# A change to a kernel

A Trainium2 kernel in raw Bass. Each change is traced through the code before it is run; then its result is given, and at the end why.

## The inputs

The reference program's inputs, by name, type and shape:

~~~text
x: float32 [16, 56, 128]
ctx_512: float32 [16, 1500, 64]
L0_xattn_ln1_g: float32 [128]
L0_xattn_ln1_b: float32 [128]
L0_xattn_ln2_g: float32 [128]
L0_xattn_ln2_b: float32 [128]
L0_xattn_a1_wq: float32 [16, 128, 32]
L0_xattn_a1_wk: float32 [16, 128, 32]
L0_xattn_a1_wv: float32 [16, 128, 32]
L0_xattn_a1_li1_w: float32 [512, 128]
L0_xattn_a1_li1_b: float32 [128]
L0_xattn_a1_lnx_g: float32 [128]
L0_xattn_a1_lnx_b: float32 [128]
L0_xattn_a1_lny_g: float32 [128]
L0_xattn_a1_lny_b: float32 [128]
L0_xattn_a1_ln3_g: float32 [128]
L0_xattn_a1_ln3_b: float32 [128]
L0_xattn_a1_li2_w: float32 [128, 512]
L0_xattn_a1_li2_b: float32 [512]
L0_xattn_a1_li3_w: float32 [512, 128]
L0_xattn_a1_li3_b: float32 [128]
L0_xattn_a2_wq: float32 [16, 128, 32]
L0_xattn_a2_wk: float32 [16, 64, 32]
L0_xattn_a2_wv: float32 [16, 64, 32]
L0_xattn_a2_li1_w: float32 [512, 128]
L0_xattn_a2_li1_b: float32 [128]
L0_xattn_a2_lnx_g: float32 [128]
L0_xattn_a2_lnx_b: float32 [128]
L0_xattn_a2_lny_g: float32 [64]
L0_xattn_a2_lny_b: float32 [64]
L0_xattn_a2_ln3_g: float32 [128]
L0_xattn_a2_ln3_b: float32 [128]
L0_xattn_a2_li2_w: float32 [128, 512]
L0_xattn_a2_li2_b: float32 [512]
L0_xattn_a2_li3_w: float32 [512, 128]
L0_xattn_a2_li3_b: float32 [128]
L0_ffn_w_gate: float32 [8, 128]
L0_ffn_W1: float32 [8, 128, 512]
L0_ffn_b1: float32 [8, 512]
L0_ffn_W2: float32 [8, 512, 128]
L0_ffn_b2: float32 [8, 128]
L1_xattn_Wq: float32 [128, 128]
L1_xattn_bq: float32 [128]
L1_xattn_Wk: float32 [64, 128]
L1_xattn_bk: float32 [128]
L1_xattn_Wv: float32 [64, 128]
L1_xattn_bv: float32 [128]
L1_xattn_Wo: float32 [128, 128]
L1_xattn_bo: float32 [128]
L1_ffn_Wg: float32 [128, 8]
L1_ffn_bg: float32 [8]
L1_ffn_W1: float32 [8, 128, 512]
L1_ffn_b1: float32 [8, 512]
L1_ffn_W2: float32 [8, 512, 128]
L1_ffn_b2: float32 [8, 128]
~~~

## The kernel

This version passes the check below. Parts that the changes do not touch are left out, as marked.

~~~python
from contextlib import ExitStack
import concourse.bass as bass
from concourse import mybir
F32 = mybir.dt.float32
F32R = mybir.dt.float32r
ALU = mybir.AluOpType
ACT = mybir.ActivationFunctionType
AX = mybir.AxisListType
NB, SQ, CH = 16, 56, 128
NTOK = NB * SQ
TP = 112
NT = NTOK // TP
CTX_C = 64
NE, HID = 8, 512
NF = HID // 128
EPS = 1e-5
class Kit:
    def __init__(self, nc, ctx):
        self.nc, self.ctx = nc, ctx
        self.shared_sems, self.chains = {}, {}
    def sb(self, name, shape, dt=F32):
        return self.ctx.enter_context(self.nc.sbuf_tensor(name, shape, dt))
    def sem(self, name):
        return self.ctx.enter_context(self.nc.semaphore(name))
    def shared(self, name, adds):
        if name not in self.shared_sems:
            self.shared_sems[name] = [self.sem(name), 0]
        sem, base = self.shared_sems[name]
        self.shared_sems[name][1] += adds
        return sem, base
# ... lines 31 to 34 left out
class Chain:
    def __init__(self, eng, sem, n=0, record=None):
        self.eng, self.sem, self.n, self.record = eng, sem, n, record
    def then(self, ins):
        self.n += 1
        if self.record is not None:
            self.record[1] = self.n
        ins.then_inc(self.sem, 1)
        self.eng.wait_ge(self.sem, self.n)
# ... lines 44 to 47 left out
def layer_norm(nc, K, name, X, XA, outs=(), affine=None, prefetch=None):
# ... lines 49 to 53 left out
    xa_ready, xa0 = K.shared("ln_xa", 4)
# ... lines 55 to 57 left out
    def copy_out(eng, out, half, bank):
        dst, gain, bias = out
        src, d = K.ps[:, bank + half, 0:448], dst[:, 448 * half:448 * half + 448]
# ... lines 61 to 66 left out
    with nc.Block() as block:
# ... lines 68 to 72 left out
        def _(dve):
            for half in range(2):
# ... lines 75 to 83 left out
                nc.vector.tensor_scalar(rstd[0:TP, 0, t], mv[0:TP, t, 1], EPS, None, ALU.add).then_inc(var_ready, 1)
# ... lines 85 to 91 left out
            if affine is not None:
                dst, gain, bias = affine
                for half in range(2):
                    t = slice(HT * half, HT * half + HT)
                    dve.wait_ge(xa_ready, xa0 + 2 * half + 2)
                    nc.vector.tensor_tensor(dst[0:TP, t, :], XA[0:TP, t, :], over_tiles(gain, HT),
                                            ALU.mult).then_inc(gain_done, 1)
# ... lines 99 to 106 left out
        def _(pool):
            for half in range(2):
                t = slice(HT * half, HT * half + HT)
                pool.wait_ge(var_ready, var0 + half + 1)
                nc.gpsimd.tensor_tensor(rstd[0:TP, 1, t], rstd[0:TP, 0, t], K.mhalf12[0:TP, 0:HT],
                                        ALU.pow).then_inc(rstd_ready, 1)
                pool.wait_ge(rstd_ready, rstd0 + half + 1)
        if outs:
            @block.tensor
            def _(pe):
                for o in range(len(outs)):
                    for n in range(NT):
                        if o == 0 and n % 2 == 0:
                            pe.wait_ge(xa_ready, xa0 + n // 2 + 1)
# ... lines 121 to 129 left out
def fold_query_weights(nc, K, name, WQ, WK, nchunk, mask, M, WQT, WKM, bq=None, qbias=None):
# ... lines 131 to 133 left out
    qb_ready = K.sem(f"{name}_qb") if bq is not None else None
    with nc.Block() as block:
        @block.tensor
        def _(pe):
# ... lines 138 to 152 left out
            if bq is not None:
# ... lines 154 to 159 left out
        def _(dve):
            o = K.chain(dve, "fold_chain")
            for c in range(nchunk):
# ... lines 163 to 166 left out
                o.then(nc.vector.tensor_copy(K.wkt[:, :], K.ps[:, 0, 128:192]))
                nc.vector.tensor_tensor(WKM[:, :, :], over_tiles(K.wkt[:, :], nh),
                                        mask.unsqueeze(2).broadcast_to([128, nh, 64]),
                                        ALU.mult).then_inc(wkm_ready, 1)
                dve.wait_ge(wkm_ready, c + 1)
                dve.wait_ge(m_ready, c + 1)
                for b in range(max(1, nh * 64 // 512)):
                    w = min(512, nh * 64)
                    k = w // 64
                    for half in range(2):
                        last = nc.vector.tensor_copy(
                            M[:, nh * c + k * b:nh * c + k * b + k, 64 * half:64 * half + 64],
                            K.ps[:, 1 + b, 0:w].rearrange("p (h c) -> p h c", h=k))
                last.then_inc(m_copied, 1)
# ... lines 181 to 191 stand in the diff
            for W, src in ((WQ, xT), (WK, yT)):
                for c in range(4):
                    for half in range(2):
                        if k >= 8:
                            pe.wait_ge(proj_copied, k - 7)
                        nc.tensor.matmul(K.ps[:, k % 8, 0:448], W[:, 128 * c:128 * c + 128],
                                         src[:, 448 * half:448 * half + 448],
# ... lines 199 to 201 left out
        def _(act):
            for k in range(16):
                dst, c, half = (qT, kT)[k // 8], k % 8 // 2, k % 2
# ... lines 205 to 215 left out
    def wait_from_second(eng, sem, p, value):
        if not isinstance(p, int) or value > 0:
# ... lines 218 to 227 left out
    with nc.Block() as block:
        @block.gpsimd
        def _(pool):
            def emit(p, par, lag, cur):
                if cur:
                    e = E[par][0:120, :, 0:SQ]
                    pool.wait_ge(sum_done, p + 1)
                    nc.gpsimd.tensor_tensor(e, e, over_tiles(K.mask[0:120, :], H), ALU.mult).then_inc(mask_done, 1)
# ... lines 236 to 281 left out
        def _(dve):
# ... lines 283 to 291 left out
            def emit(p, par, lag, cur):
# ... lines 293 to 298 left out
                if lag:
# ... lines 300 to 302 left out
                    nc.vector.tensor_tensor(before, before, SM[0:120, :].unsqueeze(2).broadcast_to([120, H, SQ]),
                                            ALU.mult).then_inc(norm_done, 1)
                if cur:
# ... lines 306 to 308 left out
                    nc.vector.tensor_reduce(mx, sc, axis=AX.X, op=ALU.max).then_inc(mx_done, 1)
                    dve.wait_ge(mx_done, p + 1)
                    wait_from_second(dve, tr_done, p, 2 * p - 2)
                    nc.vector.tensor_tensor(E[par][0:120, :, 0:SQ].rearrange("p (b h) t -> p b h t", b=2), sc,
                                            mx.unsqueeze(3).broadcast_to([120, 2, 8, SQ]),
                                            ALU.subtract).then_inc(sub_done, 1)
                    if not isinstance(p, int) or p + 1 < NT:
                        slices(p + 1)
                if cur:
# ... lines 318 to 320 left out
                    nc.vector.tensor_reduce(SM[0:120, :], E[par][0:120, :, 0:SQ], axis=AX.X,
                                            op=ALU.add).then_inc(sum_done, 1)
                    dve.wait_ge(sum_done, p + 1)
                    nc.vector.reciprocal(SM[0:120, :], SM[0:120, :]).then_inc(rec_done, 1)
# ... lines 325 to 327 left out
        def _(act):
            def emit(p, par, lag, cur):
                if lag:
                    wait_from_second(act, o_done, p, 2 * p - 2)
                    for u in range(2):
                        act.wait_ge(v_done, 2 * p - 1 + u)
                        nc.scalar.copy(VS[0:120, u, :], K.ps[0:120, (6, 2)[u], 0:512]).then_inc(v_copied, 1)
                if cur:
                    act.wait_ge(sub_done, p + 1)
                    nc.scalar.activation(E[par][0:120, :, 0:SQ], E[par][0:120, :, 0:SQ], ACT.Exp,
                                         scale=scale).then_inc(ex_done, 1)
# ... lines 339 to 349 left out
def normalise_attention(nc, K, name, Zall, oT, sel, vbias, zt, rzt, prefetch=None):
# ... lines 351 to 363 left out
    with nc.Block() as block:
# ... lines 365 to 377 left out
        def _(pe):
            pe.wait_ge(rec_done, k0 + 1)
            nc.tensor.transpose(K.ps[0:112, 0, 0:128], Zall[:, :], K.ident[:, :]).then_inc(zt_done, 1)
# ... lines 381 to 391 left out
        def _(dve):
            nc.vector.reciprocal(Zall[:, :], Zall[:, :]).then_inc(rec_done, 1)
# ... lines 394 to 400 left out
            nc.vector.tensor_tensor(RL, rz, RH.bitcast(F32), ALU.subtract).then_inc(rl_done, 1)
            for k in range(2 * nchunk):
# ... lines 403 to 405 left out
                nc.vector.tensor_tensor(oT[:, c, cols], oT[:, c, cols], K.ps[:, 1 + k % 2, 0:448],
                                        ALU.mult).then_inc(bc_used, 1)
                if vbias is not None:
                    dve.wait_ge(bc_used, bc0 + k + 1)
                    nc.vector.tensor_scalar(oT[:, c, cols], oT[:, c, cols], vbias, None, ALU.add)
def project_and_add(nc, K, name, dst, terms, bias, srcT, W):
# ... lines 412 to 414 left out
    with nc.Block() as block:
        @block.gpsimd
        def _(pool):
            o = Chain(pool, base_done, base0)
            o.then(nc.gpsimd.tensor_tensor(dst[0:TP, :, :], terms[0][0:TP, :, :], over_tiles(bias), ALU.add))
            for t in terms[1:]:
                o.then(nc.gpsimd.tensor_tensor(dst[0:TP, :, :], dst[0:TP, :, :], t[0:TP, :, :], ALU.add))
        @block.tensor
        def _(pe):
            for n in range(NT):
                for c in range(nchunk):
                    last = nc.tensor.matmul(K.ps[0:TP, n // 4, 128 * (n % 4):128 * (n % 4) + 128],
                                            srcT[:, c, TP * n:TP * n + TP], W[:, c, :],
# ... lines 428 to 430 left out
        @block.vector
        def _(dve):
            dve.wait_ge(base_done, base0 + len(terms))
            for half in range(2):
# ... lines 435 to 443 stand in the diff
                f, half = k % NF, k // NF
                nc.tensor.matmul(K.ps[:, k, 0:448], W[:, 128 * f:128 * f + 128],
                                 xT[:, 448 * half:448 * half + 448], start=True, stop=True).then_inc(h_done, 1)
        @block.scalar
        def _(act):
            for k in range(2 * NF):
                f, half = k % NF, k // NF
                act.wait_ge(h_done, h0 + k + 1)
                nc.scalar.activation(hT[:, f, 448 * half:448 * half + 448], K.ps[:, k, 0:448], ACT.Gelu,
                                     bias=bias[:, f:f + 1])
class ExpertLoader:
    def __init__(self, nc, W1_dram, W2_dram, Wb1, Wb2, w1_loaded, w2_loaded):
        self.W1, self.W2, self.Wb1, self.Wb2 = W1_dram, W2_dram, Wb1, Wb2
        self.w1_loaded, self.w2_loaded = w1_loaded, w2_loaded
    def first(self, sp, e, u):
        sp.dma_start(self.Wb1[:, u, :], self.W1[bass.ds(e, 1), :, :].rearrange("e c h -> (e c) h")
                     ).then_inc(self.w1_loaded[u], 16)
    def second(self, sp, e, u):
        sp.dma_start(self.Wb2[:, u, :, :], self.W2[bass.ds(e, 1), :, :].rearrange("e (f p) d -> (e p) f d", p=128)
                     ).then_inc(self.w2_loaded[u], 16)
def mixture(nc, K, name, X, xT, gate_w, gate_b, top, b1c, b2, load, Wb1, Wb2, hT, bufs):
    G, G2, EQ, SMALL, CW, CWT = bufs
# ... lines 466 to 473 left out
    XH, XL = K.YH[:, 0, 0:NTOK], K.YH[:, 1, 0:NTOK]
    W1H = K.YL[:, 0, 0:2 * HID].rearrange("p (u h) -> p u h", u=2)
    W1L = K.YL[:, 1, 0:2 * HID].rearrange("p (u h) -> p u h", u=2)
# ... lines 477 to 501 left out
    def dve_token_parts(dve):
        nc.vector.tensor_copy(XH, xT[:, :]).then_inc(xh_done, 1)
        dve.wait_ge(xh_done, k0 + 1)
        nc.vector.tensor_tensor(XL, xT[:, :], XH.bitcast(F32), ALU.subtract)
    def dve_gates(dve):
# ... lines 507 to 523 left out
        nc.vector.tensor_tensor(g, g, bc(0), ALU.subtract).then_inc(sub_done, 1)
# ... lines 525 to 531 left out
        else:
# ... lines 533 to 535 left out
            nc.vector.tensor_tensor(cw, cw, g, ALU.mult).then_inc(cw_done, 1)
# ... lines 537 to 545 left out
    with nc.Block() as block:
# ... lines 547 to 556 left out
        def _(pe):
# ... lines 558 to 568 left out
            def output(t, v):
                u, half = divmod(v, 2)
                pe.wait_ge(g_done, 16 * t + 4 * v + 4)
                if half == 0:
                    pe.wait_ge(load.w2_loaded[u], 16 * t + 16)
# ... lines 574 to 595 left out
        def _(act):
            def turn(t):
                for v in range(UNITS):
# ... lines 599 to 603 left out
                    for f in range(NF):
                        act.wait_ge(h_done, 16 * t + 4 * v + f + 1)
                        nc.scalar.activation(hT[:, v % 2, f, :], K.ps[:, f, 0:448], ACT.Gelu,
                                             bias=B1S[:, u, f:f + 1]).then_inc(g_done, 1)
# ... lines 608 to 613 left out
        def _(dve):
# ... lines 615 to 617 left out
            def columns(t, u):
# ... lines 619 to 624 left out
                dve.wait_ge(load.w1_loaded[u], 16 * t + 16)
                nc.vector.tensor_copy(W1H[:, u, :], Wb1[:, u, :]).then_inc(wh_done, 1)
                dve.wait_ge(wh_done, 2 * t + u + 1)
                nc.vector.tensor_tensor(W1L[:, u, :], Wb1[:, u, :], W1H[:, u, :].bitcast(F32),
                                        ALU.subtract).then_inc(split_done, 1)
            def turn(t, last_turn=False):
                for v in range(UNITS):
# ... lines 632 to 641 left out
                    for i in range(4):
                        n = 4 * half + i
                        last = nc.vector.scalar_tensor_tensor(
                            X[0:TP, n, :], K.ps[0:TP, 4 + v % 2, 128 * i:128 * i + 128],
                            CWS[0:TP, u, n:n + 1], X[0:TP, n, :], ALU.mult, ALU.add)
# ... lines 647 to 656 left out
BLOCKS = 7
# ... lines 658 to 660 left out
TT = 125
NTT = 12
GC = GT * TT
# ... lines 664 to 671 left out
def misc_at(m, lag, nxt):
    if m in (1, 2, 3):
        return ("y", 0, m - 1)
    if m in (8, 9, 10) and nxt:
        return ("y", 1, m - 8)
    if m in Q_STEPS and nxt:
        return ("q", 0, Q_STEPS.index(m))
# ... lines 679 to 698 stand in the diff
    sc_done = sem("sc_done")
    mxp_done, mx_done = sem("mxp_done"), sem("mx_done")
    ex_shared, ex_done = sem("ex_shared"), sem("ex_done")
    tr_done = sem("tr_done")
    cp = [sem(f"cp{g}") for g in range(GROUPS)]
# ... lines 704 to 710 stand in the diff
            emit(p, True, True, True)
        emit(7, True, True, False)
        emit(8, True, False, False)
    def pe_free_t_bank(pe, p, m, g, misc, lag, cur, nxt):
# ... lines 715 to 721 left out
        before = misc_at(m - 1, lag, nxt) if g == 0 and m > 0 and cur else None
# ... lines 723 to 736 left out
    def pe_y_transposes(beta, par, g, bank):
        for j in range(GT):
            last = nc.tensor.transpose(ps[:, bank, TT * j:TT * j + TT], yt[:, par, GT * g + j, :],
                                       ident[0:TT, 0:TT])
        last.then_inc(yT_done, 1)
    def pe_q(p_next, k, bank):
        for h in range(4):
            last = nc.tensor.matmul(ps[:, bank, 112 * h:112 * h + 112], M[:, 4 * k + h, :],
                                    xT[:, bass.ds(112 * p_next, 112)], start=True, stop=True)
        last.then_inc(q_done, 1)
    def pe_o(bank):
        for h in range(16):
            if nchunk == 4:
                j, c, first, final = h % 4, h // 4, True, True
            else:
                j, c, first, final = h // 4, 0, h % 4 == 0, h % 4 == 3
# ... lines 753 to 775 left out
    def pe_pair(pe):
        def emit(p, lag, cur, nxt):
            for m in range(STEPS if cur else BLOCKS):
                par, i = divmod(m, BLOCKS)
                n = 14 * p + m
                for g in range(GROUPS):
# ... lines 782 to 791 left out
                    if g == 2:
                        misc = misc_at(m, lag, nxt)
                        if misc and (cur or misc[0] == "o"):
# ... lines 795 to 797 left out
                            if kind == "y":
                                beta = 2 * p + 1 + mp
                                if with_ln:
                                    pe.wait_ge(yn_done, beta + 1)
                                else:
                                    pe.wait_ge(y_loaded[(1 + mp) % 2], 16 * (beta - (1 + mp) % 2) + 32)
# ... lines 804 to 809 left out
                    if cur:
                        if i == 0 and g == 0:
                            pe.wait_ge(ql_done, 2 * p + par + 1)
                            pe.wait_ge(yl_done, 2 * p + par + 1)
# ... lines 814 to 831 left out
    def copy_group(eng, copy, p, m, g, lag):
        slot = 3 * m + g
        n2 = 14 * p + m - 2
        par, i = divmod((m - 2) % STEPS, BLOCKS)
# ... lines 836 to 840 left out
        copy(PT[0:TT, par, GT * g:GT * g + GT, 128 * i:128 * i + 128],
             ps[0:TT, t_bank(slot), :].rearrange("p (j c) -> p j c", j=GT)).then_inc(cp[g], 1)
    def act_pair(act):
        def emit(p, lag, cur, nxt):
            for m in range(STEPS if cur else BLOCKS):
# ... lines 846 to 849 left out
                if (cur and m >= 1) or (lag and m == 0):
# ... lines 851 to 856 left out
                    nc.scalar.activation(P[:, pm % 2, 2 * GC:3 * GC], ps[:, 2, 0:GC], ACT.Exp,
                                         bias=NM[:, pm:pm + 1], scale=scale,
                                         accum_out=ZP[:, pm, 0:1]).then_inc(ex_shared, 1)
                    b = (pm % 2) * 3
                    nc.scalar.activation(P[:, pm % 2, 0:2 * GC].rearrange("p (a b) -> p a b", a=2),
                                         ps[:, b:b + 2, 0:GC], ACT.Exp, bias=NM[:, pm:pm + 1],
                                         scale=scale, accum_out=ZP[:, pm, 1:2]).then_inc(ex_done, 1)
# ... lines 864 to 866 left out
                if misc and (cur or misc[0] == "o"):
# ... lines 868 to 873 left out
                    elif kind == "o":
                        act.wait_ge(o_done, p)
                        nc.scalar.copy(oT[:, :, bass.ds(112 * (p - 1), 112)],
# ... lines 877 to 886 left out
    def act_y_copy(act, beta, k, bank, first):
        act.wait_ge(yT_done, 3 * beta + k + 1)
        if not first:
            act.wait_ge(yl_done, beta)
        nc.scalar.copy(YF[:, GC * k:GC * k + GC], ps[:, bank, 0:GC]).then_inc(yT_copied, 1)
    def act_q_copy(act, p, k, bank, first):
        act.wait_ge(q_done, 4 * p + k + 1)
        if not first:
# ... lines 895 to 897 left out
    def dve_q_copy(dve, p, k, bank, first):
        dve.wait_ge(q_done, 4 * p + k + 1)
        if not first:
            dve.wait_ge(ql_done, 2 * p)
        nc.vector.tensor_tensor(QF[:, 4 * k:4 * k + 4, :],
                                ps[:, bank, 0:448].rearrange("p (h t) -> p h t", h=4),
                                qbias[:, 4 * k:4 * k + 4].unsqueeze(2).broadcast_to([128, 4, 112]),
                                ALU.add).then_inc(q_copied, 1)
# ... lines 906 to 909 left out
        nc.vector.tensor_copy(Q[:, par, :].rearrange("p (h s) -> p h s", h=16),
                              QF[:, :, 56 * par:56 * par + 56]).then_inc(qh_done, 1)
    def dve_y_high(dve, beta, par, old):
        dve.wait_ge(yT_copied, 3 * beta + 3)
# ... lines 914 to 929 stand in the diff
                par, i = divmod(m, BLOCKS)
                n = 14 * p + m
                if cur and m == 0:
                    dve_q_high(dve, p, 1, lag)
                if nxt and m == 12:
                    dve_q_high(dve, p + 1, 0, True)
                if cur and m == 4:
                    dve_y_high(dve, 2 * p + 1, 1, lag)
# ... lines 938 to 946 stand in the diff
                    b = (m % 2) * 3
                    dve.wait_ge(sc_done, 3 * n + 2)
                    nc.vector.tensor_reduce(MP[:, m, 0:1], ps[:, b:b + 2, 0:GC], axis=AX.XY, op=ALU.max)
                    dve.wait_ge(sc_done, 3 * n + 3)
                    nc.vector.tensor_reduce(MP[:, m, 1:2], ps[:, 2, 0:GC], axis=AX.X,
                                            op=ALU.max).then_inc(mxp_done, 1)
                    dve.wait_ge(mxp_done, n + 1)
                    nc.vector.tensor_scalar(NM[:, m:m + 1], MP[:, m, 0:1], MP[:, m, 1:2], -scale,
                                            ALU.max, ALU.mult).then_inc(mx_done, 1)
                misc = misc_at(m, lag, nxt)
# ... lines 957 to 969 stand in the diff
            o.pool.wait_ge(sc_done, 21 * (beta - 1))
        nc.gpsimd.tensor_tensor(YL[:, par, :], YF[:, :], YH[:, par, :].bitcast(F32),
                                ALU.subtract).then_inc(yl_done, 1)
        o.pool.wait_ge(yl_done, beta + 1)
    def pool_q_low(o, beta, p, par):
        o.pool.wait_ge(qh_done, beta + 1)
        nc.gpsimd.tensor_tensor(Q[64:128, par, :].rearrange("p (h s) -> p h s", h=16),
                                QF[64:128, :, 56 * par:56 * par + 56],
                                Q[64:128, par, :].rearrange("p (h s) -> p h s", h=16).bitcast(F32),
                                ALU.subtract).then_inc(ql_done, 1)
        o.pool.wait_ge(ql_done, beta + 1)
    def pool_yv(o, beta, par, old):
        if with_ln:
            o.pool.wait_ge(yn_done, beta + 1)
        else:
            o.pool.wait_ge(y_loaded[par], 16 * (beta - par) + 32)
        if old:
            o.pool.wait_ge(pv_done, 2 * beta - 2)
        nc.gpsimd.tensor_tensor(yv[:, par, :, :], yt[:, par, :, 0:64], K.zero_bc, ALU.add).then_inc(yv_done, 1)
        o.pool.wait_ge(yv_done, beta + 1)
    def pool_z(o, beta, par):
        o.pool.wait_ge(ex_done, 7 * beta + 7)
# ... lines 992 to 1031 stand in the diff
                    pool_q_low(o, beta + 1, p, 1)
                if cur:
                    pool_yv(o, beta, par, lag)
# ... lines 1035 to 1047 stand in the diff
        @block.sync
        def _(sp):
# ... lines 1050 to 1061 stand in the diff
                    if with_ln:
                        sp.wait_ge(yn_done, k - 1)
                    else:
                        sp.wait_ge(yv_done, k - 1)
                        sp.wait_ge(yT_done, 3 * k - 3)
                    load(k, par)
        @block.tensor
        def _(pe):
# ... lines 1070 to 1073 left out
            if with_ln:
                pe.wait_ge(yn_done, 1)
            else:
                pe.wait_ge(y_loaded[0], 32)
# ... lines 1078 to 1086 left out
        def _(act):
            if qbias is None:
                for k in range(4):
                    act_q_copy(act, 0, k, 5 + k % 2, True)
            for g in range(3):
                act_y_copy(act, 0, g, 5 + g % 2, True)
            for_pairs(act, act_pair(act))
        @block.vector
        def _(dve):
# ... lines 1096 to 1122 stand in the diff
    o.then(nc.gpsimd.memset(t, 1.0))
    o.then(nc.gpsimd.affine_select(t, t, pattern=[[1, width]], compare_op=ALU.is_ge, fill=0.0,
                                   base=0, channel_multiplier=-group))
    o.then(nc.gpsimd.affine_select(t, t, pattern=[[-1, width]], compare_op=ALU.is_ge, fill=0.0,
                                   base=group - 1, channel_multiplier=group))
def group_mask(pool_order, nc, t, heads, group):
    o = pool_order
    o.then(nc.gpsimd.memset(t, 1.0))
    o.then(nc.gpsimd.affine_select(t, t, pattern=[[-group, heads]], compare_op=ALU.is_ge, fill=0.0,
                                   base=0, channel_multiplier=1))
    o.then(nc.gpsimd.affine_select(t, t, pattern=[[group, heads]], compare_op=ALU.is_ge, fill=0.0,
                                   base=group - 1, channel_multiplier=-1))
class Arena:
    def __init__(self, flat):
        self.flat, self.at = flat, 0
# ... lines 1138 to 1152 left out
def build(nc, d, out, K):
    xin = d["x"].rearrange("b s c -> (b s) c")
    yout = out.rearrange("b s c -> (b s) c")
    K.ps = K.ctx.enter_context(nc.psum_tensor("ps", [128, 8, 512], F32))
    arena = K.sb("arena", [128, 2 * NTT * 896])
    K.PT = arena[:, :].rearrange("p (u j c) -> p u j c", u=2, j=NTT)
    K.P = K.sb("P", [128, 2, NTT * TT])
    K.YH, K.YL = K.sb("YH", [128, 2, NTT * TT], F32R), K.sb("YL", [128, 2, NTT * TT], F32R)
    K.YF = K.sb("YF", [128, NTT * TT])
    K.yt = K.sb("yt", [TT, 2, NTT, 128])
    K.yv, K.yraw = K.sb("yv", [TT, 2, NTT, 64]), K.sb("yraw", [TT, 2, NTT, 64])
    K.QF, K.Q = K.sb("QF", [128, 16, TP]), K.sb("Q", [128, 2, 16 * SQ], F32R)
    K.U = K.sb("U", [128, 16, TP])
    K.NM, K.MP, K.ZP = K.sb("NM", [128, STEPS]), K.sb("MP", [128, STEPS, 2]), K.sb("ZP", [128, STEPS, 2])
    K.LNS = K.sb("LNS", [128, 2, 3, NTT])
    K.b1s, K.cws = K.sb("b1s", [128, 2, NF]), K.sb("cws", [TP, 2, NT])
    K.ln_stats, K.ln_mv = K.sb("ln_stats", [TP, NT, 6]), K.sb("ln_mv", [TP, NT, 2])
    K.ln_rstd = K.sb("ln_rstd", [TP, 2, NT])
    X = K.sb("X", [TP, NT, CH])
    xnT = K.sb("xnT", [128, NTOK])
    oT = K.sb("oT", [128, 4, NTOK])
    Zall = K.sb("Zall", [128, BLOCKS * NB])
    M = K.sb("M", [128, 16, 128])
    wv = K.sb("wv", [128, 16, 32])
    qbias = K.sb("qbias", [128, 16])
    K.ident = K.sb("ident", [128, 128])
    K.mhalf12, inv64 = K.sb("mhalf12", [128, NTT]), K.sb("inv64", [TT, NTT])
    eps12, zero = K.sb("eps12", [TT, NTT]), K.sb("zero", [TT, 1])
    K.inv64, K.eps12 = inv64[:, :], eps12[:, :]
    K.zero_bc = zero[:, :].unsqueeze(2).broadcast_to([TT, NTT, CTX_C])
    K.expert_m8 = K.sb("expert_m8", [TP, NT, NE])
    hm0, hm1 = K.sb("hm0", [128, 4]), K.sb("hm1", [128, 16])
    lny = K.sb("lny", [TT, 2, CTX_C])
# ... lines 1186 to 1195 left out
    def col(v):
        a, b = at[v]
        return cols[:, a:b]
    K.z_dram = nc.dram_tensor("z_scratch", [BLOCKS * NB, 128], F32).ap()
    A = Arena(arena)
# ... lines 1201 to 1203 left out
    qT, kT = A.take(4, NTOK + 8), A.take(4, NTOK)
    hT = arena[:, qT_at:qT_at + NF * NTOK].rearrange("p (f t) -> p f t", f=NF)
    a1 = {k: A.take(512) for k in ("wq", "wk", "wv")}
    li1, li2, li3 = A.take(4, CH), A.take(HID), A.take(NF, CH)
    QS, KS, YS, VS = A.take(4, CH), A.take(4, 2, 4 * SQ), A.take(2, CH), A.take(2, 512)
    E, AT, MX, SM = A.take(16, 64), A.take(8, 120), A.take(16), A.take(16)
    E2 = arena[:, NT * CH:NT * CH + 16 * 64].rearrange("p (h s) -> p h s", h=16)
    K.wkt = A.take(CTX_C)
# ... lines 1212 to 1216 left out
    K.mask = mask
    A1, A2 = "L0_xattn_a1_", "L0_xattn_a2_"
    x_loaded, rows_loaded, vecs_loaded = K.sem("x_loaded"), K.sem("rows_loaded"), K.sem("vecs_loaded")
    a1_loaded, a2_loaded = K.sem("a1_loaded"), K.sem("a2_loaded")
    const_step = K.sem("const_step")
    cols_done = K.sem("cols_done")
    def bcast(v, n=TP):
        return v.unsqueeze(0).broadcast_to([n, v.shape[0]])
# ... lines 1225 to 1228 left out
    def load_vectors(sp):
        for v in VECS:
            sp.dma_start(stage[at[v][0]:at[v][1], :], d[v].unsqueeze(0)).then_inc(vecs_loaded, 16)
        for v, n in MATS:
            src = d[v]
            if len(src.shape) == 1:
                src = src.rearrange("(f p) -> f p", p=128)
            elif src.shape[1] == HID:
                src = src.rearrange("e (f p) -> (e f) p", p=128)
            sp.dma_start(stage[at[v][0]:at[v][1], :], src).then_inc(vecs_loaded, 16)
        sp.wait_ge(rows_loaded, 32)
    def load_a1(sp):
        for k in ("wq", "wk", "wv"):
            sp.dma_start(heads_of(a1[k]), by_head(d[A1 + k])).then_inc(a1_loaded, 16)
        sp.dma_start(li1, d[A1 + "li1_w"].rearrange("(c p) o -> p c o", p=128)).then_inc(a1_loaded, 16)
        sp.dma_start(li2, d[A1 + "li2_w"]).then_inc(a1_loaded, 16)
        sp.dma_start(li3, d[A1 + "li3_w"].rearrange("(c p) o -> p c o", p=128)).then_inc(a1_loaded, 16)
        sp.wait_ge(vecs_loaded, 16 * (len(VECS) + len(MATS)))
    def load_a2(sp):
# ... lines 1248 to 1260 stand in the diff
            sp.dma_start(X[:, :, :], row_tiles(xin)).then_inc(x_loaded, 16)
            for k in ("ln1_g", "ln1_b"):
                sp.dma_start(rows[k], bcast(d["L0_xattn_" + k])).then_inc(rows_loaded, 16)
            sp.wait_ge(x_loaded, 16)
        @block.vector
        def _(dve):
            nc.vector.memset(K.mhalf12[:, :], -0.5)
            nc.vector.memset(inv64[:, :], 1.0 / CTX_C)
            nc.vector.memset(eps12[:, :], EPS)
            nc.vector.memset(zero[:, :], 0.0)
            nc.vector.memset(QS, 0.0)
            nc.vector.memset(KS, 0.0)
            nc.vector.memset(YS, 0.0)
            nc.vector.memset(E, 0.0)
            nc.vector.memset(E2, 0.0)
            nc.vector.memset(qT[:, :, NTOK:NTOK + 8], 0.0)
# ... lines 1277 to 1279 left out
        def _(pool):
            o = Chain(pool, const_step)
            o.then(nc.gpsimd.memset(K.ident[:, :], 1.0))
            o.then(nc.gpsimd.affine_select(K.ident[:, :], K.ident[:, :], pattern=[[-1, 128]],
                                           compare_op=ALU.is_equal, fill=0.0, base=0, channel_multiplier=1))
            for t, base in ((mask, 0), (mask_b, 64)):
                o.then(nc.gpsimd.memset(t, 1.0))
                o.then(nc.gpsimd.affine_select(t, t, pattern=[[1, SQ]], compare_op=ALU.is_gt, fill=0.0,
                                               base=base, channel_multiplier=-1))
            o.then(nc.gpsimd.affine_select(mask_b, mask_b, pattern=[[0, SQ]], compare_op=ALU.is_ge, fill=0.0,
                                           base=-64, channel_multiplier=1))
# ... lines 1291 to 1296 stand in the diff
    with nc.Block() as block:
        @block.tensor
        def _(pe):
            nc.tensor.transpose(K.ps[:, 0, 0:ncols], stage[0:ncols, :], K.ident[0:ncols, 0:ncols]
                                ).then_inc(cols_done, 1)
        @block.vector
        def _(dve):
            dve.wait_ge(cols_done, 1)
            nc.vector.tensor_copy(cols[:, :], K.ps[:, 0, 0:ncols])
    layer_norm(nc, K, "ln_xy", X, XA,
# ... lines 1307 to 1323 stand in the diff
    li1, li2, li3 = B.take(4, CH), B.take(HID), B.take(NF, CH)
    li1_b, li3_b = B.take(CH, parts=TP), B.take(CH, parts=TP)
    zt, rzt = B.take(CH), B.take(16, SQ)
    sel = B.take(4, CH)
# ... lines 1328 to 1339 left out
    def load_post(sp):
        for dst, src in ((li1, d[A2 + "li1_w"].rearrange("(c p) o -> p c o", p=128)),
                         (li1_b, bcast(d[A2 + "li1_b"])), (li3_b, bcast(d[A2 + "li3_b"])),
                         (li2, d[A2 + "li2_w"]),
                         (li3, d[A2 + "li3_w"].rearrange("(c p) o -> p c o", p=128)),
                         (XI[0:TP, :, :], row_tiles(xin))):
            sp.dma_start(dst, src).then_inc(post_loaded, 16)
        sp.wait_ge(post_loaded, 96)
    selector("sel0", 4, 32)
    normalise_attention(nc, K, "nrm0", Zall, oT, sel, None, zt, rzt, prefetch=load_post)
    project_and_add(nc, K, "xa0_out", XO, [X], li1_b, oT, li1)
    layer_norm(nc, K, "ln3b", XO, XA, outs=[(xnT, col(A2 + "ln3_g"), col(A2 + "ln3_b"))])
    hidden_layer(nc, K, "ff2", xnT, li2, col(A2 + "li2_b"), hT)
    project_and_add(nc, K, "ff2_out", X, [X, XO, XI], li3_b, hT, li3)
# ... lines 1354 to 1356 left out
    def load_m0(sp):
        sp.dma_start(b2, d["L0_ffn_b2"]).then_inc(m0_small, 16)
        for u in range(2):
            load0.first(sp, u, u)
            load0.second(sp, u, u)
        sp.wait_ge(m0_small, 16)
    layer_norm(nc, K, "ln_m0", X, XA, outs=[(xnT, None, None)], prefetch=load_m0)
    mixture(nc, K, "moe0", X, xnT, col("L0_ffn_w_gate"), None, 2, col("L0_ffn_b1"), b2, load0,
            Wb1, Wb2, hM, moe)
    l1_loaded, wv_zero = K.sem("l1_loaded"), K.sem("wv_zero")
    with nc.Block() as block:
        @block.vector
        def _(dve):
            nc.vector.memset(wv[:, :, :], 0.0).then_inc(wv_zero, 1)
        @block.sync
        def _(sp):
# ... lines 1373 to 1375 left out
            src = d["L1_xattn_Wv"].rearrange("c (a j k) -> c a j k", j=4, k=8)
            dst = wv[:, :, :].rearrange("p (a j) k -> p a j k", j=4)
            for half in range(2):
                for j in range(4):
                    sp.dma_start(dst[64 * half:64 * half + 64, :, j, 8 * j:8 * j + 8], src[:, :, j, :]
                                 ).then_inc(l1_loaded, 16)
    layer_norm(nc, K, "ln_x3", X, XA, outs=[(xnT, None, None)], prefetch=lambda sp: sp.wait_ge(l1_loaded, 160))
# ... lines 1383 to 1389 stand in the diff
        sp.dma_start(li1_b, bcast(d["L1_xattn_bo"])).then_inc(wo_loaded, 16)
        sp.wait_ge(wo_loaded, 32)
    selector("sel1", 1, 8)
    normalise_attention(nc, K, "nrm1", Zall, oT1, sel, col("L1_xattn_bv"), zt, rzt, prefetch=load_wo)
    project_and_add(nc, K, "xa1_out", X, [X], li1_b, oT1, Wo)
# ... lines 1395 to 1397 left out
    def load_m1(sp):
        sp.dma_start(b2, d["L1_ffn_b2"]).then_inc(m1_small, 16)
        sp.dma_start(gw, d["L1_ffn_Wg"]).then_inc(m1_small, 16)
        sp.dma_start(bg, bcast(d["L1_ffn_bg"])).then_inc(m1_small, 16)
        for u in range(2):
            load1.first(sp, u, u)
            load1.second(sp, u, u)
        sp.wait_ge(m1_small, small0 + 48)
    layer_norm(nc, K, "ln_m1", X, XA, outs=[(xnT, None, None)], prefetch=load_m1)
    mixture(nc, K, "moe1", X, xnT, gw, bg, 1, col("L1_ffn_b1"), b2, load1, Wb1, Wb2, hM, moe)
    out_stored = K.sem("out_stored")
    with nc.Block() as block:
        @block.sync
        def _(sp):
            sp.dma_start(row_tiles(yout), X[:, :, :]).then_inc(out_stored, 16)
# ... lines 1413 to 1428 left out
~~~

## The check

Each version is built for the chip and then run in the instruction-level simulator with its race detector on. The run must end, and the outputs must be finite and agree with the reference within bounds. A version can fail by a data race, a semaphore race, a deadlock, NaN or inf, wrong values, a read of memory that it has not written, or a refusal by the build. The simulator fills memory that was never written with NaN and refuses most reads of bytes that still belong to an earlier tile.

## Change 1, to the kernel above

~~~diff
--- before.py
+++ after.py
@@ -181,11 +181,14 @@
             if bq is not None:
                 dve.wait_ge(qb_ready, 1)
                 nc.vector.tensor_copy(qbias[:, :], K.ps[:, 3, 0:16])
-def self_attention(nc, K, xT, yT, qT, kT, WQ, WK, WV, oT, bufs, scale):
+def self_attention(nc, K, xT, yT, qT, kT, WQ, WK, WV, oT, bufs, scale, beside):
     QS, KS, YS, VS, E, AT, MX, SM = bufs
     H, D = 16, 32
     proj_done, proj_copied = K.sem("sa_proj"), K.sem("sa_projc")
     with nc.Block() as block:
+        block.vector(beside[0])
+        block.gpsimd(beside[1])
+        block.sync(beside[2])
         @block.tensor
         def _(pe):
             k = 0
@@ -435,9 +438,13 @@
                 dve.wait_ge(mm_done, mm0 + half + 1)
                 nc.vector.tensor_tensor(dst[0:TP, 4 * half:4 * half + 4, :], dst[0:TP, 4 * half:4 * half + 4, :],
                                         K.ps[0:TP, half, :].rearrange("p (n c) -> p n c", n=4), ALU.add)
-def hidden_layer(nc, K, name, xT, W, bias, hT):
+def hidden_layer(nc, K, name, xT, W, bias, hT, beside=None):
     h_done, h0 = K.shared("hidden_h", 2 * NF)
     with nc.Block() as block:
+        if beside is not None:
+            block.vector(beside[0])
+            block.gpsimd(beside[1])
+            block.sync(beside[2])
         @block.tensor
         def _(pe):
             for k in range(2 * NF):
@@ -679,20 +686,94 @@
     if m == O_STEP and lag:
         return ("o", 0, 0)
     return None
-def cross_attention(nc, K, name, ctx_dram, xT, M, qbias, scale, wv, oT, Zall, with_ln,
-                    g_bc=None, b_bc=None):
+LN_STEPS = 7
+class PoolOrder:
+    def __init__(self, pool, step, base):
+        self.pool, self.step, self.base, self.k = pool, step, base, 0
+    def then(self, ins):
+        ins.then_inc(self.step, 1)
+        self.k += 1
+        self.pool.wait_ge(self.step, self.base + self.k)
+class ContextNorm:
+    def __init__(self, nc, K, name, ctx_dram, g_bc, b_bc):
+        self.nc, self.K, self.g_bc, self.b_bc = nc, K, g_bc, b_bc
+        self.LNS, self.yt, self.yraw = K.LNS, K.yt, K.yraw
+        self.ctx_v = ctx_dram.rearrange("b (r j) c -> b r j c", j=NTT)
+        self.y_loaded = [K.sem(f"{name}_y_loaded0"), K.sem(f"{name}_y_loaded1")]
+        self.y_sum1, self.y_sum2 = K.sem(f"{name}_y_sum1"), K.sem(f"{name}_y_sum2")
+        self.y_cent, self.y_sq = K.sem(f"{name}_y_cent"), K.sem(f"{name}_y_sq")
+        self.yn_done = K.sem(f"{name}_yn_done")
+        self.pool_step = K.sem(f"{name}_pool_step")
+        self.yT_done = None
+    def load(self, sp, k, par):
+        src = self.ctx_v[bass.ds(k, 1), :, :, :].rearrange("b r j c -> (b r) j c")
+        sp.dma_start(self.yraw[:, par, :, :], src).then_inc(self.y_loaded[par], 16)
+    def first(self, beta):
+        def dve_part(dve):
+            self.dve_y_sum1(dve, beta, beta)
+            self.dve_y_sum2(dve, beta, beta)
+        def pool_part(pool):
+            o = PoolOrder(pool, self.pool_step, LN_STEPS * beta)
+            self.pool_ln1(o, beta, beta)
+            self.pool_ln2(o, beta, beta)
+        def sp_part(sp):
+            self.load(sp, beta, beta)
+        return dve_part, pool_part, sp_part
+    def dve_y_sum1(self, dve, beta, par):
+        dve.wait_ge(self.y_loaded[par], 8 * (beta - par) + 16)
+        if not (isinstance(beta, int) and beta < 2):
+            dve.wait_ge(self.yn_done, beta - 1)
+        self.nc.vector.tensor_reduce(self.LNS[0:TT, par, 0, :], self.yraw[:, par, :, :], axis=AX.X,
+                                op=ALU.add).then_inc(self.y_sum1, 1)
+    def dve_y_sum2(self, dve, beta, par):
+        dve.wait_ge(self.y_sq, beta + 1)
+        self.nc.vector.tensor_reduce(self.LNS[0:TT, par, 1, :], self.yt[:, par, :, 0:64], axis=AX.X,
+                                op=ALU.add).then_inc(self.y_sum2, 1)
+    def pool_ln1(self, o, beta, par):
+        o.pool.wait_ge(self.y_sum1, beta + 1)
+        ymean = self.LNS[0:TT, par, 0, :]
+        o.then(self.nc.gpsimd.tensor_tensor(self.LNS[0:TT, par, 2, :], ymean, self.K.inv64, ALU.mult))
+        self.nc.gpsimd.tensor_tensor(self.yraw[:, par, :, :], self.yraw[:, par, :, :],
+                                self.LNS[0:TT, par, 2, :].unsqueeze(2).broadcast_to([TT, NTT, 64]),
+                                ALU.subtract).then_inc(self.y_cent, 1)
+        o.pool.wait_ge(self.y_cent, beta + 1)
+        if self.yT_done is not None:
+            o.pool.wait_ge(self.yT_done, 3 * (beta - 2) + 3)
+        self.nc.gpsimd.tensor_tensor(self.yt[:, par, :, 0:64], self.yraw[:, par, :, :], self.yraw[:, par, :, :],
+                                ALU.mult).then_inc(self.y_sq, 1)
+        o.pool.wait_ge(self.y_sq, beta + 1)
+    def pool_ln2(self, o, beta, par):
+        o.pool.wait_ge(self.y_sum2, beta + 1)
+        o.then(self.nc.gpsimd.tensor_tensor(self.LNS[0:TT, par, 1, :], self.LNS[0:TT, par, 1, :], self.K.inv64, ALU.mult))
+        o.then(self.nc.gpsimd.tensor_tensor(self.LNS[0:TT, par, 1, :], self.LNS[0:TT, par, 1, :], self.K.eps12, ALU.add))
+        o.then(self.nc.gpsimd.tensor_tensor(self.LNS[0:TT, par, 1, :], self.LNS[0:TT, par, 1, :], self.K.mhalf12[0:TT, :], ALU.pow))
+        o.then(self.nc.gpsimd.tensor_tensor(self.yraw[:, par, :, :], self.yraw[:, par, :, :],
+                                       self.LNS[0:TT, par, 1, :].unsqueeze(2).broadcast_to([TT, NTT, 64]),
+                                       ALU.mult))
+        o.then(self.nc.gpsimd.tensor_tensor(self.yraw[:, par, :, :], self.yraw[:, par, :, :],
+                                       self.g_bc.unsqueeze(1).broadcast_to([TT, NTT, 64]), ALU.mult))
+        o.then(self.nc.gpsimd.tensor_tensor(self.yt[:, par, :, 0:64], self.yraw[:, par, :, :],
+                                       self.b_bc.unsqueeze(1).broadcast_to([TT, NTT, 64]), ALU.add))
+        self.nc.gpsimd.tensor_tensor(self.yt[:, par, :, 64:128], self.yraw[:, par, :, :],
+                                self.b_bc.unsqueeze(1).broadcast_to([TT, NTT, 64]),
+                                ALU.add).then_inc(self.yn_done, 1)
+        o.pool.wait_ge(self.yn_done, beta + 1)
+def cross_attention(nc, K, name, ctx_dram, xT, M, qbias, scale, wv, oT, Zall, norm):
     nchunk = oT.shape[1]
     ps, ident = K.ps, K.ident
     PT, P, YH, YL, YF, yt, yv, yraw = K.PT, K.P, K.YH, K.YL, K.YF, K.yt, K.yv, K.yraw
     QF, Q, U, NM, MP, ZP = K.QF, K.Q, K.U, K.NM, K.MP, K.ZP
-    LNS = K.LNS
     def sem(s):
         return K.sem(f"{name}_{s}")
-    y_loaded = [sem("y_loaded0"), sem("y_loaded1")]
-    y_sum1, y_cent, y_sq, y_sum2 = sem("y_sum1"), sem("y_cent"), sem("y_sq"), sem("y_sum2")
-    yn_done = sem("yn_done")
+    with_ln = norm is not None
+    if with_ln:
+        y_loaded, yn_done = norm.y_loaded, norm.yn_done
+    else:
+        y_loaded = [sem("y_loaded0"), sem("y_loaded1")]
     yv_done = sem("yv_done")
     yT_done, yT_copied = sem("yT_done"), sem("yT_copied")
+    if with_ln:
+        norm.yT_done = yT_done
     yh_done, yl_done = sem("yh_done"), sem("yl_done")
     q_done, q_copied = sem("q_done"), sem("q_copied")
     qh_done, ql_done = sem("qh_done"), sem("ql_done")
@@ -704,7 +785,6 @@
     pv_done, u_done = sem("pv_done"), sem("u_done")
     o_done, o_copied = sem("o_done"), sem("o_copied")
     z_done = sem("z_done")
-    pool_step = sem("pool_step")
     def for_pairs(eng, emit):
         emit(0, False, True, True)
         with eng.Fori(1, 7) as p:
@@ -914,16 +994,6 @@
         if old:
             dve.wait_ge(sc_done, 21 * (beta - 1))
         nc.vector.tensor_copy(YH[:, par, :], YF[:, :]).then_inc(yh_done, 1)
-    def dve_y_sum1(dve, beta, par):
-        dve.wait_ge(y_loaded[par], 8 * (beta - par) + 16)
-        if not (isinstance(beta, int) and beta < 2):
-            dve.wait_ge(yn_done, beta - 1)
-        nc.vector.tensor_reduce(LNS[0:TT, par, 0, :], yraw[:, par, :, :], axis=AX.X,
-                                op=ALU.add).then_inc(y_sum1, 1)
-    def dve_y_sum2(dve, beta, par):
-        dve.wait_ge(y_sq, beta + 1)
-        nc.vector.tensor_reduce(LNS[0:TT, par, 1, :], yt[:, par, :, 0:64], axis=AX.X,
-                                op=ALU.add).then_inc(y_sum2, 1)
     def dve_pair(dve):
         def emit(p, lag, cur, nxt):
             for m in range(STEPS if cur else BLOCKS):
@@ -938,9 +1008,9 @@
                 if nxt and m == 11:
                     dve_y_high(dve, 2 * p + 2, 0, True)
                 if with_ln and nxt and i == 1:
-                    dve_y_sum1(dve, 2 * p + par + 2, par)
+                    norm.dve_y_sum1(dve, 2 * p + par + 2, par)
                 if with_ln and nxt and i == 3:
-                    dve_y_sum2(dve, 2 * p + par + 2, par)
+                    norm.dve_y_sum2(dve, 2 * p + par + 2, par)
                 if (lag and m < 2) or (cur and m >= 2):
                     copy_group(dve, nc.vector.tensor_copy, p, m, 1, lag)
                 if cur:
@@ -957,13 +1027,6 @@
                 if misc and cur and misc[0] == "q" and qbias is not None:
                     dve_q_copy(dve, p + 1, misc[2], t_bank(3 * m + 3), False)
         return emit
-    class PoolOrder:
-        def __init__(self, pool, base):
-            self.pool, self.base, self.k = pool, base, 0
-        def then(self, ins, more=None):
-            ins.then_inc(pool_step, 1)
-            self.k += 1
-            self.pool.wait_ge(pool_step, self.base + self.k)
     def pool_y_low(o, beta, par, old):
         o.pool.wait_ge(yh_done, beta + 1)
         if old:
@@ -992,40 +1055,10 @@
         nc.gpsimd.tensor_tensor(Zall[:, bass.ds(7 * beta, 7)], ZP[:, 7 * par:7 * par + 7, 0],
                                 ZP[:, 7 * par:7 * par + 7, 1], ALU.add).then_inc(z_done, 1)
         o.pool.wait_ge(z_done, beta + 1)
-    def pool_ln1(o, beta, par):
-        o.pool.wait_ge(y_sum1, beta + 1)
-        ymean = LNS[0:TT, par, 0, :]
-        o.then(nc.gpsimd.tensor_tensor(LNS[0:TT, par, 2, :], ymean, K.inv64, ALU.mult))
-        nc.gpsimd.tensor_tensor(yraw[:, par, :, :], yraw[:, par, :, :],
-                                LNS[0:TT, par, 2, :].unsqueeze(2).broadcast_to([TT, NTT, 64]),
-                                ALU.subtract).then_inc(y_cent, 1)
-        o.pool.wait_ge(y_cent, beta + 1)
-        if not (isinstance(beta, int) and beta < 2):
-            o.pool.wait_ge(yT_done, 3 * (beta - 2) + 3)
-        nc.gpsimd.tensor_tensor(yt[:, par, :, 0:64], yraw[:, par, :, :], yraw[:, par, :, :],
-                                ALU.mult).then_inc(y_sq, 1)
-        o.pool.wait_ge(y_sq, beta + 1)
-    def pool_ln2(o, beta, par):
-        o.pool.wait_ge(y_sum2, beta + 1)
-        o.then(nc.gpsimd.tensor_tensor(LNS[0:TT, par, 1, :], LNS[0:TT, par, 1, :], K.inv64, ALU.mult))
-        o.then(nc.gpsimd.tensor_tensor(LNS[0:TT, par, 1, :], LNS[0:TT, par, 1, :], K.eps12, ALU.add))
-        o.then(nc.gpsimd.tensor_tensor(LNS[0:TT, par, 1, :], LNS[0:TT, par, 1, :], K.mhalf12[0:TT, :], ALU.pow))
-        o.then(nc.gpsimd.tensor_tensor(yraw[:, par, :, :], yraw[:, par, :, :],
-                                       LNS[0:TT, par, 1, :].unsqueeze(2).broadcast_to([TT, NTT, 64]),
-                                       ALU.mult))
-        o.then(nc.gpsimd.tensor_tensor(yraw[:, par, :, :], yraw[:, par, :, :],
-                                       g_bc.unsqueeze(1).broadcast_to([TT, NTT, 64]), ALU.mult))
-        o.then(nc.gpsimd.tensor_tensor(yt[:, par, :, 0:64], yraw[:, par, :, :],
-                                       b_bc.unsqueeze(1).broadcast_to([TT, NTT, 64]), ALU.add))
-        nc.gpsimd.tensor_tensor(yt[:, par, :, 64:128], yraw[:, par, :, :],
-                                b_bc.unsqueeze(1).broadcast_to([TT, NTT, 64]),
-                                ALU.add).then_inc(yn_done, 1)
-        o.pool.wait_ge(yn_done, beta + 1)
-    LN_STEPS = 7
     PRE = 2 * LN_STEPS if with_ln else 0
     def pool_pair(pool):
         def emit(p, lag, cur, nxt):
-            o = PoolOrder(pool, PRE + 2 * LN_STEPS * p)
+            o = PoolOrder(pool, norm.pool_step if with_ln else None, PRE + 2 * LN_STEPS * p)
             for par in range(2 if cur else 1):
                 beta = 2 * p + par
                 if cur and par == 0:
@@ -1035,13 +1068,13 @@
                 if par == 1 or lag:
                     pool_z(o, beta - 1, (par + 1) % 2)
                 if with_ln and nxt:
-                    pool_ln1(o, beta + 2, par)
+                    norm.pool_ln1(o, beta + 2, par)
                 if (par == 0 and cur) or nxt:
                     pool_y_low(o, beta + 1, (par + 1) % 2, lag or par == 1)
                 if par == 1 and nxt:
                     pool_q_low(o, beta + 1, p + 1, 0)
                 if with_ln and nxt:
-                    pool_ln2(o, beta + 2, par)
+                    norm.pool_ln2(o, beta + 2, par)
         return emit
     ctx_v = ctx_dram.rearrange("b (r j) c -> b r j c", j=NTT)
     with nc.Block() as block:
@@ -1050,12 +1083,13 @@
             def load(k, par):
                 src = ctx_v[bass.ds(k, 1), :, :, :].rearrange("b r j c -> (b r) j c")
                 if with_ln:
-                    sp.dma_start(yraw[:, par, :, :], src).then_inc(y_loaded[par], 16)
+                    norm.load(sp, k, par)
                 else:
                     for half in range(2):
                         sp.dma_start(yt[:, par, :, 64 * half:64 * half + 64], src).then_inc(y_loaded[par], 16)
-            load(0, 0)
-            load(1, 1)
+            if not with_ln:
+                load(0, 0)
+                load(1, 1)
             with sp.Fori(0, 7) as p:
                 for par in range(2):
                     k = 2 * p + 2 + par
@@ -1096,27 +1130,15 @@
             if qbias is not None:
                 for k in range(4):
                     dve_q_copy(dve, 0, k, 5 + k % 2, True)
-            if with_ln:
-                dve_y_sum1(dve, 0, 0)
-                dve_y_sum1(dve, 1, 1)
             dve_q_high(dve, 0, 0, False)
-            if with_ln:
-                dve_y_sum2(dve, 0, 0)
             dve_y_high(dve, 0, 0, False)
-            if with_ln:
-                dve_y_sum2(dve, 1, 1)
+            dve.wait_ge(yh_done, 1)
+            nc.vector.tensor_tensor(YL[:, 0, :], YF[:, :], YH[:, 0, :].bitcast(F32),
+                                    ALU.subtract).then_inc(yl_done, 1)
             for_pairs(dve, dve_pair(dve))
         @block.gpsimd
         def _(pool):
-            o = PoolOrder(pool, 0)
-            if with_ln:
-                pool_ln1(o, 0, 0)
-                pool_ln2(o, 0, 0)
-            pool_q_low(o, 0, 0, 0)
-            pool_y_low(o, 0, 0, False)
-            if with_ln:
-                pool_ln1(o, 1, 1)
-                pool_ln2(o, 1, 1)
+            pool_q_low(PoolOrder(pool, None, 0), 0, 0, 0)
             for_pairs(pool, pool_pair(pool))
 def block_selector(pool_order, nc, t, width, group):
     o = pool_order
@@ -1248,13 +1270,13 @@
         for k in ("ln2_g", "ln2_b", "a1_li1_b", "a1_li3_b"):
             sp.dma_start(rows[k], bcast(d["L0_xattn_" + k])).then_inc(rows_loaded, 16)
         for i, k in enumerate(("g", "b")):
-            sp.dma_start(lny[:, i, :], bcast(d[A2 + "lny_" + k], TT)).then_inc(a2_loaded, 16)
+            sp.dma_start(lny[:, i, :], bcast(d[A2 + "lny_" + k], TT)).then_inc(rows_loaded, 16)
         sp.dma_start(heads_of(WQ2), by_head(d[A2 + "wq"])).then_inc(a2_loaded, 16)
         sp.dma_start(heads_of(WK2, 64), by_head(d[A2 + "wk"])).then_inc(a2_loaded, 16)
         for half in range(2):
             sp.dma_start(wv[64 * half:64 * half + 64, :, :], by_head(d[A2 + "wv"])).then_inc(a2_loaded, 16)
         sp.wait_ge(a1_loaded, 96)
-        sp.wait_ge(rows_loaded, 96)
+        sp.wait_ge(rows_loaded, 128)
     with nc.Block() as block:
         @block.sync
         def _(sp):
@@ -1291,6 +1313,7 @@
             o.then(nc.gpsimd.tensor_tensor(mask, mask, mask_b, ALU.add))
             group_mask(o, nc, hm0[:, :], 4, 32)
             group_mask(o, nc, hm1[:, :], 16, 8)
+    norm = ContextNorm(nc, K, "xa0", d["ctx_512"], lny[:, 0, :], lny[:, 1, :])
     layer_norm(nc, K, "ln_in", X, XA, prefetch=load_vectors)
     layer_norm(nc, K, "ln1", XA, XA, affine=(X, rows["ln1_g"], rows["ln1_b"]),
                prefetch=load_a1)
@@ -1307,17 +1330,16 @@
                outs=[(xnT, col(A1 + "lnx_g"), col(A1 + "lnx_b")), (ynT, col(A1 + "lny_g"), col(A1 + "lny_b"))],
                prefetch=load_a2)
     self_attention(nc, K, xnT, ynT, qT, kT, a1["wq"], a1["wk"], a1["wv"], oT,
-                   (QS, KS, YS, VS, (E, E2), AT, MX, SM), 32 ** -0.5)
+                   (QS, KS, YS, VS, (E, E2), AT, MX, SM), 32 ** -0.5, beside=norm.first(0))
     project_and_add(nc, K, "sa_out", XO, [X], rows["a1_li1_b"], oT, li1)
     layer_norm(nc, K, "ln3a", XO, XA, outs=[(xnT, col(A1 + "ln3_g"), col(A1 + "ln3_b"))])
-    hidden_layer(nc, K, "ff1", xnT, li2, col(A1 + "li2_b"), hT)
+    hidden_layer(nc, K, "ff1", xnT, li2, col(A1 + "li2_b"), hT, beside=norm.first(1))
     project_and_add(nc, K, "ff1_out", X, [X, XO], rows["a1_li3_b"], hT, li3)
     layer_norm(nc, K, "ln2", X, XA, affine=(X, rows["ln2_g"], rows["ln2_b"]))
     layer_norm(nc, K, "ln_x2", X, XA, outs=[(xnT, col(A2 + "lnx_g"), col(A2 + "lnx_b"))],
-               prefetch=lambda sp: sp.wait_ge(a2_loaded, 96))
+               prefetch=lambda sp: sp.wait_ge(a2_loaded, 64))
     fold_query_weights(nc, K, "fold0", WQ2, WK2, 4, hm0[:, :], M, WQT, WKM)
-    cross_attention(nc, K, "xa0", d["ctx_512"], xnT, M, None, 32 ** -0.5, wv, oT, Zall, True,
-                    g_bc=lny[:, 0, :], b_bc=lny[:, 1, :])
+    cross_attention(nc, K, "xa0", d["ctx_512"], xnT, M, None, 32 ** -0.5, wv, oT, Zall, norm)
     B = Arena(arena)
     XA, XO, XI = B.take(NT, CH), B.take(NT, CH), B.take(NT, CH)
     hT = B.take(NF, NTOK)
@@ -1383,7 +1405,7 @@
     K.wkt = wkt1
     fold_query_weights(nc, K, "fold1", WQ1, WK1, 1, hm1[:, :], M, WQT1, WKM1, bq=col("L1_xattn_bq"), qbias=qbias)
     oT1 = oT[:, 0:1, :]
-    cross_attention(nc, K, "xa1", d["ctx_512"], xnT, M, qbias, 8 ** -0.5, wv, oT1, Zall, False)
+    cross_attention(nc, K, "xa1", d["ctx_512"], xnT, M, qbias, 8 ** -0.5, wv, oT1, Zall, None)
     wo_loaded = K.sem("wo_loaded")
     def load_wo(sp):
         sp.dma_start(Wo[:, 0, :], d["L1_xattn_Wo"]).then_inc(wo_loaded, 16)
~~~

### Trace

1. The diff, in order.
 - `self_attention` gains `beside`, registered on vector, gpsimd and sync in its first Block. `hidden_layer` gains the same as an option.
 - `LN_STEPS`, `PoolOrder` and a new class `ContextNorm` move to module level. The class owns `y_loaded`, `y_sum1`, `y_sum2`, `y_cent`, `y_sq`, `yn_done`, `pool_step`, and uses `yraw`, `yt`, `LNS`.
 - `cross_attention` takes `norm`. It loses its local helpers, the first two loads and the first two normalisations.
 - The first `YL` moves from Pool to DVE.
 - The `lny` loads move from `a2_loaded` to `rows_loaded`, with thresholds 96 to 128 and 96 to 64.
 - `build` makes `norm`, passes `first(0)` to self attention and `first(1)` to `ff1`, and passes `None` for xa1.

2. Does the added registration collide with an engine already used in that Block? `hidden_layer` prints tensor and scalar only. The first Block of `self_attention` prints tensor and `def _(act)` with 16 projection copies. Lines 205 to 215 are left out, but they lie between the act body and `wait_from_second`. No second vector, gpsimd or sync body is visible.

3. `first(0)` by hand.
 - SP: `load(sp, 0, 0)` raises `y_loaded[0]` to 16.
 - DVE: `wait_ge(y_loaded[0], 8*0+16)` is 16, the full DMA count, which the Trainium skill's DMA page requires before the data counts as landed. The `yn_done` wait is skipped because beta is the int 0. The reduce raises `y_sum1` to 1.
 - Pool: waits `y_sum1` 1, then one `then` takes `pool_step` to 1. It centres `yraw`, with `y_cent` 1 waited, and squares into `yt`, with `y_sq` 1.
 - DVE: `dve_y_sum2` waits `y_sq` 1 and gives `y_sum2` 1.
 - Pool: six more `then` calls take `pool_step` to 7. The last add gives `yn_done` 1, and that is waited.
 No cycle: each wait names an earlier increment in the chain.

4. `first(1)`: beta = par = 1. The wait on `y_loaded[1]` is 8*(1-1)+16 = 16. `y_sum1`, `y_sq`, `y_sum2`, `y_cent` and `yn_done` go to 2. The Pool base is `LN_STEPS * 1` = 7, so `pool_step` ends at 14. `cross_attention` uses `PRE` = 14, and pair p starts at 14+14p, two normalisations of seven steps each. The numbers join up.

5. Does `self.yT_done` being `None` drop a needed wait? The old test skipped it for int beta below 2. Both `first` calls are traced before `cross_attention` sets `norm.yT_done`. In pair 0, beta+2 = 2 gives a wait of 3*0+3 = 3, as needed: three transpose groups of beta 0 have read `yt[:, 0]`. In the loop, p = 3 par 1 normalises beta 9 and waits 24, covering beta 7 and earlier. The last normalised context is 15, reached at p = 6 par 1; pair 7 has `nxt` False.

6. Are the inputs of the early normalisation ready? `K.inv64`, `K.eps12` and `K.mhalf12` are memset in the initial Block. `lny` is now counted in `rows_loaded`: 2 + 4 + 2 DMAs of 16 are 128, and `sp.wait_ge(rows_loaded, 128)` is in `load_a2`, the prefetch of `ln_xy`, one Block before self attention. The remaining `a2_loaded` DMAs are wq, wk and two wv, four of 16, so 64. The earlier wait `rows_loaded, 32` runs before the six new issues on the same SP stream, so later increments cannot meet it.

7. Can another user spoil `yt`, `yraw` or `LNS` between `first(0)` and xa0? All three are own `K.sb` tensors. `layer_norm` has `ln_stats`, `ln_mv`, `ln_rstd`; the arena is separate. Placements in 1201 to 1203 and 1212 to 1216 (`WQ2`, `WQT`, `XA`, `rows`) are left out. `yt` and `yraw` have 125 partitions, so a 128-partition weight or `ynT` cannot live there; a 112-partition buffer is not excluded by printed lines. No printed line shows such a use.

8. SP in xa0 now starts with k = 2: `wait_ge(yn_done, 1)`, already 2, so `yraw[:, 0]` is reloaded at once. Its last reader is the final add of beta 0, which increments `yn_done` itself. `y_loaded[0]` becomes 32, and `dve_y_sum1(2, 0)` waits 8*2+16 = 32. For k = 15: the wait is 14, `y_loaded[1]` reaches 128, and the reduction waits 8*14+16 = 128. Fine at both ends.

9. The removed Pool block took these with it: the q-low call (kept), `pool_y_low(0)` with its `yh_done` 1 and `yl_done` 1 waits, and the LN parts. On DVE the new op follows `dve_y_high(0)`, which waits `yT_copied` 3, so `YF` is complete. `dve.wait_ge(yh_done, 1)` covers the same-engine read of `YH`; the Trainium skill's VectorE page says the drain alone does not. Both inputs start at partition 0, in one quadrant, and an F32R output on DVE occurs in `XL` too.

10. Question: `yl_done` now has two incrementing engines; can value 1 or 2 be met by the wrong one? Pool's first increment is in `pool_y_low(1)` after `yh_done` 2. That comes from `dve_y_high(1)`, which needs `yT_copied` 6. ACT's copies for beta 1 wait `yl_done` at least 1, and only the DVE op can supply that. So DVE's increment precedes Pool's by a semaphore chain, and Pool's wait for 2 is ordered after both. The same chain protects `YF` from being overwritten early.

11. `YL[:, 0]` is next written by Pool for beta 2, after `sc_done` 21, so PE's scores of beta 0, which waited `yl_done` 1, have read it. `YH[:, 0]` likewise waits `sc_done`. PE's first wait `yn_done, 1` is met on entry. Pool's `pool_q_low` waits `qh_done` 1 from `dve_q_high(0)`, which stands before the y work on DVE: no cycle.

12. xa1: `norm` is `None`, `with_ln` False. `y_loaded` is local, `load(0, 0)` and `load(1, 1)` stay, and `PoolOrder(pool, None, ...)` is used only through `o.pool`, since `then` is called only in the LN parts. The DVE `YL` op applies there as well, with the step 10 chain unchanged. `ff2` leaves `beside` at `None`.

13. Names: `TT`, `NTT`, `bass`, `ALU`, `AX` are module level; `norm` is built after `K.inv64`, `K.yraw` and `K.LNS`. The removed `g_bc` and `b_bc` are no longer read in `cross_attention`. No SBUF tensor is added, and fewer semaphores are made.

14. Weighing: no fault follows from the printed lines. The riskiest new access is DVE's write of `YL[:, 0]` with a shared `yl_done`, closed by `act.wait_ge(yl_done, beta)`. The remaining doubt is an alias on `yt` or `yraw` in unprinted placements. The forecast is a pass.

Verdict before the run: it passes the check (chance of passing: 86 in 100).

### Result

The version passed the check.

## Why change 1 passed

A near version failed with a data race:

~~~text
RaceCondition: Single-core race (core 0)
READ(LNS) without proper synchronization with prior op WRITE(LNS) which is Pool instruction #47, but this READ is only synchronized with Pool instructions through #46.
Prior Instruction I-1530 :  PL TensorTensor wait:S[xa0_y_sum1]>=2 out=[dt.float32@LNS_set+60:[[72, 125], [1, 12]]] in=[dt.float32@LNS_set+36:[[72, 125], [1, 12]], dt.float32@inv64_set:[[12, 125], [1, 12]]] op=AluOpType.mult  update:S[xa0_pool_step]++1
[cut]
~~~

From that version to this one:

~~~diff
--- before.py
+++ after.py
@@ -687,5 +687,5 @@
         return ("o", 0, 0)
     return None
-LN_STEPS = 5
+LN_STEPS = 7
 class PoolOrder:
     def __init__(self, pool, step, base):
~~~

The delicate place is the hand-set base of `pool_step`. `PoolOrder.then` waits for `self.base + self.k`, and `first(beta)` makes a new order with base `LN_STEPS * beta`. One normalisation calls `then` seven times, once in `pool_ln1` and six times in `pool_ln2`, so `first(0)` leaves `pool_step` at 7. With `LN_STEPS = 7`, the first `then` of `first(1)` waits for 8, a value that only its own multiply supplies. `PRE` is 14 and pair p starts at 14 + 14p, so the loop carries on exactly.

The near version has `LN_STEPS = 5`. There that wait is for 6, already met by 7, and holds nothing. The message names I-1530: it waits for `xa0_y_sum1` at 2, so beta is 1, and it writes LNS+60, which is 36 + 2*12, the slice `[par, 2]` for par 1. It updates `xa0_pool_step`. The racing READ is cut off; it is likely the `ALU.subtract` that follows. "only synchronized with Pool instructions through #46" fits a wait met before #47.

The rule comes from the message, with the count from the code: the checker wants Pool synchronized through the producer before a same-engine read on Pool, in this kernel by a wait that its producer alone can satisfy. The effect of the near version on a chip was not run.

The trace in hindsight. The forecast was right. Step 4 decided it, on the count in step 3: base 7 for beta 1, an end at 14, and `PRE` = 14 with pairs at 14+14p. The near run shows that this equality carries the safety, though step 14 named `YL[:, 0]` as the riskiest access and not the base. Steps 2 and 7 rested partly on left-out lines (further bodies in that Block, placements that might alias `yt` or `yraw`); the pass reports no such fault.

To carry over. When a running-count semaphore is split among several order objects with preset bases, count the increments of one unit by hand and compare them with the constant: a base that is too low makes each wait pass on earlier increments.
